# A change to a kernel

A Trainium2 kernel in raw Bass. Each change is traced through the code before it is run; then its result is given, and at the end why.

## The inputs

The reference program's inputs, by name, type and shape:

~~~text
x: float32 [4, 256, 128]
ctx_1024: float32 [4, 256, 128]
L0_xattn_Wq: float32 [128, 128]
L0_xattn_bq: float32 [128]
L0_xattn_Wk: float32 [128, 128]
L0_xattn_bk: float32 [128]
L0_xattn_Wv: float32 [128, 128]
L0_xattn_bv: float32 [128]
L0_xattn_Wo: float32 [128, 128]
L0_xattn_bo: float32 [128]
L0_ffn_W_exp: float32 [128, 512]
L0_ffn_b_exp: float32 [512]
L0_ffn_up_weights: float32 [9, 256, 2, 2]
L0_ffn_up_bias: float32 [512]
L0_ffn_down_weights: float32 [9, 256, 2, 2]
L0_ffn_W_con: float32 [512, 128]
L0_ffn_b_con: float32 [128]
L0_ffn_down_bias: float32 [128]
L1_xattn_Wq: float32 [128, 128]
L1_xattn_bq: float32 [128]
L1_xattn_Wk: float32 [128, 128]
L1_xattn_bk: float32 [128]
L1_xattn_Wv: float32 [128, 128]
L1_xattn_bv: float32 [128]
L1_xattn_Wo: float32 [128, 128]
L1_xattn_bo: float32 [128]
L1_ffn_input_ids: int32 [2, 64]
L1_ffn_gate_w: float32 [16, 128]
L1_ffn_gate_b: float32 [16]
L1_ffn_w13: float32 [16, 128, 128]
L1_ffn_w2: float32 [16, 128, 64]
L1_ffn_w13_s: float32 [128, 128]
L1_ffn_w2_s: float32 [128, 64]
~~~

## The kernel

This version passes the check below. Parts that the changes do not touch are left out, as marked.

~~~python
import concourse.bass as bass
from concourse import mybir
from contextlib import ExitStack
BATCH, SEQ, D = 4, 256, 128
TOK = BATCH * SEQ
HEADS, DH = 16, 8
PAIRS = HEADS // 2
CH = 512
NCH = TOK // CH
LAYERS = 2
UPL = 2 * BATCH
TERMS_Q = (0, 0, 0, 1, 1, 2)
TERMS_K = (0, 1, 2, 0, 1, 0)
SHIFT = DH * len(TERMS_Q)
HID = 512
BLK = HID // D
EDGE = 254
INTER = 64
EXPERTS = 16
EPAIRS = EXPERTS // 2
# ... lines 21 to 23 left out
SCALE = DH ** -0.5
EXP_LN = "natural_log_exp_and_others"
GELU = "gelu_and_others"
SILU = "silu_and_others"
BQ, BK, BO, BCON, BDOWN, BUP = 0, 2, 4, 6, 7, 8
def build_program(nc, xT, ctxT, wqkv, woq, cols, mix, bv, gate_b, wexp, wcon, eup, edn, gu, gus, w2p, w2s,
                  gwT, consts, sel, fixed, outT):
# ... lines 31 to 37 stand in the diff
        def pb(name, shape):
            return ctx.enter_context(nc.psum_tensor(name, shape, f32))
        def sem(name):
            return ctx.enter_context(nc.semaphore(name))
        eps = sb("eps", [D, 1])
        x = sb("x", [D, TOK])
        cx = sb("cx", [D, TOK])
        xn = sb("xn", [D, TOK])
        w_qkv = sb("w_qkv", [D, LAYERS, 3, D])
        w_o = sb("w_o", [D, LAYERS, 4, D])
        col = sb("col", [D, 12])
        mixc = sb("mixc", [D, 4, 2, 2, 2])
        bvb = sb("bvb", [D, LAYERS, D])
        gbb = sb("gbb", [D, EXPERTS])
        cst = sb("cst", [D, 3, D])
        selt = sb("selt", [80, EPAIRS, D], bf16)
        K = sb("K", [D, 2, PAIRS, TOK], bf16)
        Q = sb("Q", [D, PAIRS, TOK], bf16)
        V = sb("V", [D, 2 * BATCH, HEADS, 32])
        terms = sb("terms", [D, 2, 3, CH], bf16)
        rest = sb("rest", [D, 2, CH])
        P = sb("P", [D, 4, 2, 2, SEQ])
        attn = sb("attn", [D, 4, TOK])
        nm = sb("nm", [D, 2, 2, 8])
        nmT = sb("nmT", [8, 2, 2, SEQ], bf16)
# ... lines 63 to 67 left out
        w_exp = sb("w_exp", [D, BLK, D + 1])
        w_con = sb("w_con", [D, BLK, D])
        e_up = sb("e_up", [D, BLK, EDGE])
        e_dn = sb("e_dn", [D, BLK, EDGE])
        g_up = sb("g_up", [D, BLK, D + 1])
        mix_a = sb("mix_a", [D, BLK, D + 1])
        mix_b = sb("mix_b", [D, BLK, D + 1])
        w_up = sb("w_up", [D, BLK, D])
        w_dn = sb("w_dn", [D, BLK, D])
        b_up = sb("b_up", [D, BLK])
# ... lines 78 to 85 stand in the diff
        rsum = sb("rsum", [D, 2, 4])
        crest = sb("crest", [EXPERTS, CH])
        cterm = sb("cterm", [EXPERTS, 2, CH], bf16)
        combT = sb("combT", [80, 2, CH], bf16)
        gate_t = sb("gate_t", [D, 2, CH])
        prod_t = sb("prod_t", [D, 2, CH])
        hid_t = sb("hid_t", [D, 2, CH])
        SB = pb("SB", [D, 2, 2, CH])
        MB = pb("MB", [D, 2, CH])
        OB = pb("OB", [D, CH])
        GB = pb("GB", [D, CH])
        x_in = [sem(f"x_in{c}") for c in range(NCH)]
        cx_in = [sem(f"cx_in{c}") for c in range(NCH)]
        cst_in, wqkv_in, col_in, bv_in = sem("cst_in"), sem("wqkv_in"), sem("col_in"), sem("bv_in")
        ffn_in, wo_in, moe_in, fixed_in = sem("ffn_in"), sem("wo_in"), sem("moe_in"), sem("fixed_in")
        eps_set, k_zero0, k_zero1, v_ones, comb_zero = (sem(n) for n in (
# ... lines 102 to 112 stand in the diff
        fw_pool, b_built = sem("fw_pool"), sem("b_built")
        up_mm, gelu_done = sem("up_mm"), sem("gelu_done")
        comb_done, combT_done = sem("comb_done"), sem("combT_done")
        gate_mm, silu_done, prod_done, hid_done = sem("gate_mm"), sem("silu_done"), sem("prod_done"), sem("hid_done")
        hid_used, moe_added = sem("hid_used"), sem("moe_added")
        dve_self, pool_self = sem("dve_self"), sem("pool_self")
        stored = sem("stored")
        def chunk(c):
            return slice(c * CH, (c + 1) * CH)
        PROJ = [(0, 1, 0), (0, 0, 0), (0, 1, 1), (0, 0, 1), (1, 1, 0), (1, 0, 0), (1, 1, 1), (1, 0, 1)]
        NORM = [(0, 0), (0, 1), (1, 0), (2, 0), (1, 1), (2, 1), (3, 0), (3, 1)]
        def unit(U):
            l, u = divmod(U, UPL)
            return l, u // 2, u % 2
# ... lines 127 to 154 stand in the diff
            for k in range(4):
                m = maxima(later, 2 * k, 2 * k + 1) if later else []
                steps = PLAN[U, k]
                steps += m[0:1] + extra.get((k, "early"), [])
                if k == 1 and U and U not in (8, 12):
                    steps += [("weighted", U - 1, 1)]
                if k == 3:
                    steps += [("weighted", U, 0)]
                steps += m[1:]
                if k == 0 and U + 1 < UNITS and U + 1 not in (8, 12):
                    steps += [("turn", U + 1)]
                if k == 2 and U and U not in (8, 12):
                    steps += [("invert", U - 1)]
                steps += extra.get((k, "late"), [])
# ... lines 169 to 176 stand in the diff
        def do_plan(engine_steps, pair=None):
            for (U, k), steps in PLAN.items():
                if pair and U < UNITS and k >= 0:
                    pair(U, k)
                for step, *args in steps:
                    if step in engine_steps:
                        engine_steps[step](*args)
# ... lines 184 to 186 left out
        def _(pe):
            CENTRE, MEAN, EYE = (cst[:, i, :] for i in range(3))
            def mm(out, lhsT, rhs, start=True, stop=True):
                return nc.tensor.matmul(out, lhsT, rhs, start=start, stop=stop)
            def take_gb(*step):
                if gb_no:
                    pe.wait_ge(gb_read, len(gb_no))
                gb_no[step] = len(gb_no) + 1
            def centre(n):
                s, c = NORM[n]
                take_gb("centre", n)
                if s == 0:
                    pe.wait_ge(x_in[c], 16)
                    pe.wait_ge(cst_in, 16)
                mm(GB[:, :], CENTRE, x[:, chunk(c)]).then_inc(gb_made, 1)
            def average(n):
                s, c = NORM[n]
                take_gb("average", n)
                pe.wait_ge(squared, n + 1)
                mm(GB[:, :], MEAN, sq[:, c, :]).then_inc(gb_made, 1)
            def project_first_keys(c):
                if c == 0:
                    pe.wait_ge(wqkv_in, 16)
                else:
                    pe.wait_ge(k_read, 1)
                pe.wait_ge(cx_in[c], 16)
                mm(OB[:, :], w_qkv[:, 0, 1, :], cx[:, chunk(c)]).then_inc(k_projected, 1)
            def project(m):
                l, is_k, c = PROJ[m]
                take_gb("project", m)
                if not is_k:
                    pe.wait_ge(xn_done, NORM.index((2 * l, c)) + 1)
                src = cx if is_k else xn
                mm(GB[:, :], w_qkv[:, l, is_k, :], src[:, chunk(c)]).then_inc(gb_made, 1)
            def value_products(bank, l, c):
                for t in range(4):
                    at = c * CH + t * D
                    last = mm(bank[:, D * t:D * t + D], cx[:, at:at + D], w_qkv[:, l, 2, :])
                return last
            def next_values(c):
                take_gb("values", c)
                value_products(GB, 1, c).then_inc(gb_made, 1)
            def maxima(U, i):
                l, b, g = unit(U)
                k, qt = divmod(i, 2)
                p = 4 * g + k
                if i == 0 and U % 4 == 0:
                    c = b // 2
                    pe.wait_ge(stacked[PROJ.index((l, 1, c))], 2 * 16)
                    pe.wait_ge(stacked[PROJ.index((l, 0, c))], (2 + 2 * l) * 16)
                    if U == 0:
                        pe.wait_ge(fixed_in, 4 * 16)
                        pe.wait_ge(k_zero0, 2)
                    if U == 4:
                        pe.wait_ge(k_zero1, 2)
                if 8 * U + i >= 2:
                    pe.wait_ge(max_red, 8 * U + i - 1)
                elif i == 0:
                    pe.wait_ge(v_done, 2)
                q0 = b * SEQ + qt * D
                mm(MB[:, i % 2, :].rearrange("p (h s) -> p h s", h=2), Q[:, p, q0:q0 + D],
                   K[:, :, p, queries(b)]).then_inc(max_mm, 1)
            def turn(U):
                take_gb("turn", U)
                pe.wait_ge(max_red, 8 * (U + 1))
                for qt in range(2):
                    last = mm(GB[0:8, D * qt:D * qt + D], nm[:, U % 2, qt, :], EYE)
                last.then_inc(gb_made, 1)
            def scores(U, k):
# ... lines 256 to 262 stand in the diff
                    s0 = b * SEQ + kt * D
                    for hh in range(2):
                        last = mm(SB[:, i % 2, kt, hh * SEQ:(hh + 1) * SEQ], K[:, hh, 4 * g + k, s0:s0 + D],
                                  Q[:, 4 * g + k, queries(b)])
                last.then_inc(scored, 1)
            ups = []
            def weighted(U, half):
# ... lines 270 to 272 left out
                    pe.wait_ge(o_copied, U)
                    if ups:
                        pe.wait_ge(gelu_done, 3 * len(ups))
                for kt in range(2):
                    for j in range(4):
                        k, hh = 2 * half + j // 2, j % 2
                        h = 2 * (4 * g + k) + hh
# ... lines 280 to 293 stand in the diff
                    pe.wait_ge(fw_pool, 1)
                    for b in range(BLK):
                        last = mm(GB[:, D * b:D * b + D], e_up[:, b, EDGE - D:EDGE], w_exp[:, b, 0:D])
                elif step == 1:
                    for b in range(BLK):
                        last = mm(GB[:, b:b + 1], e_up[:, b, EDGE - D:EDGE], w_exp[:, b, D:D + 1])
                elif step == 2:
                    pe.wait_ge(fw_pool, 2)
                    for b in range(BLK):
                        last = mm(GB[:, D * b:D * b + D], e_dn[:, b, EDGE - D:EDGE], w_con[:, b, :])
                else:
                    pe.wait_ge(fw_pool, 3)
                    for b in range(BLK):
                        last = mm(GB[:, D * b:D * b + D], g_up[:, b, 0:D], EYE)
                last.then_inc(gb_made, 1)
            def up(c):
                take_gb("up", c)
                pe.wait_ge(xn_done, NORM.index((1, c)) + 1)
                pe.wait_ge(o_copied, up_at(c))
                for k in range(BLK):
                    if k >= 2:
                        pe.wait_ge(gelu_done, 3 * c + k - 1)
                    mm((OB, GB)[k % 2][:, :], w_up[:, k, :], xn[:, chunk(c)])\
                        .then_inc(up_mm if k < BLK - 1 else gb_made, 1)
                ups.append(c)
            def down(c):
                take_gb("down", c)
                pe.wait_ge(gelu_done, 3 * c + 3)
                for k in range(BLK):
                    last = mm(GB[:, :], w_dn[:, k, :], attn[:, k, chunk(c)], start=k == 0, stop=k == BLK - 1)
                last.then_inc(gb_made, 1)
            def router_logits(c):
                take_gb("logits", c)
                pe.wait_ge(moe_in, 7 * 16)
                pe.wait_ge(xn_done, NORM.index((3, c)) + 1)
                for t in range(4):
                    at = c * CH + t * D
                    last = mm(GB[:, 16 * t:16 * t + 16], xn[:, at:at + D], w_g[:, :])
                last.then_inc(gb_made, 1)
            def turn_weights(c):
                take_gb("comb", c)
                pe.wait_ge(comb_done, c + 1)
                for t in range(4):
                    last = mm(GB[0:16, D * t:D * t + D], route[:, 6 + c, t, :], EYE)
                last.then_inc(gb_made, 1)
            steps = {"centre": centre, "average": average, "project": project, "values": next_values,
                     "out": out_project, "fw": fw, "up": up, "down": down, "logits": router_logits,
                     "comb": turn_weights, "maximum": maxima, "turn": turn, "weighted": weighted}
# ... lines 342 to 349 stand in the diff
            for c in range(NCH):
                value_products(MB[:, c, :], 0, c).then_inc(v_mm, 1)
            pe.wait_ge(k_read, 2)
            do_plan(steps, scores)
            beside = {0: (out_project, 1, 1), 1: (centre, 7), 2: (average, 7), 3: (router_logits, 1), 6: (turn_weights, 1)}
            pe.wait_ge(exp_done, 4 * UPL * LAYERS)
            pe.wait_ge(max_red, 8 * UPL * LAYERS)
            for c in range(NCH):
                pe.wait_ge(combT_done, 2 * (c + 1))
                def down_product(e):
                    i = (EPAIRS + 1) * c + e
                    rows = D if e < EPAIRS else INTER
                    if i == 0:
                        pe.wait_ge(o_copied, UPL * LAYERS)
                    if e == 0 and c:
                        pe.wait_ge(moe_added, c)
                    if e < EPAIRS:
# ... lines 367 to 383 stand in the diff
                    if c == 0 and e in beside:
                        step, *args = beside[e]
                        step(*args)
                    if e:
                        down_product(e - 1)
# ... lines 389 to 396 stand in the diff
                    parts = ((0, 3, t), (3, 5, t[:, 0:2, :]), (5, 6, t[:, 0:1, :]))
                else:
# ... lines 399 to 406 stand in the diff
                    dst = K[64 * hh:64 * hh + SHIFT, hh, :, chunk(c)] if is_k \
                        else Q[64 * hh:64 * hh + SHIFT, :, chunk(c)]
                    src = bounce[m, :, 64 * hh:64 * hh + 64, :].rearrange("t (d p) n -> t d p n", d=DH)
                    sp.dma_start(dst, src).then_inc(stacked[m], 16)
                if l and not is_k:
                    for hh in range(2):
                        sp.dma_start(Q[64 * hh + SHIFT:64 * hh + SHIFT + 2, :, chunk(c)].bitcast(u16),
                                     fixed[1, 0:PAIRS * CH].rearrange("(p n) -> p n", p=PAIRS)
                                     .partition_broadcast(2)).then_inc(stacked[m], 16)
# ... lines 416 to 427 stand in the diff
            sp.dma_start(cx[:, chunk(1)], ctxT[:, chunk(1)]).then_inc(cx_in[1], 16)
            for hh in range(2):
                sp.dma_start(K[64 * hh + SHIFT:64 * hh + 64, hh, :, :].bitcast(u16),
                             fixed[0].rearrange("(p n) -> p n", p=PAIRS).partition_broadcast(64 - SHIFT))\
                    .then_inc(fixed_in, 16)
                sp.dma_start(Q[64 * hh + SHIFT:64 * hh + 64, :, :].bitcast(u16),
# ... lines 434 to 442 stand in the diff
            sp.wait_ge(stored, 16 * NCH)
        @block.gpsimd
        def _(pool):
            steps = [0]
            def link(ins):
# ... lines 448 to 460 stand in the diff
            nc.gpsimd.memset(V[:, :, :, DH:32], 1.0).then_inc(v_ones, 1)
# ... lines 462 to 467 stand in the diff
                at = 2 * w - 2
                old = e_up[:, :, at - w:at].unsqueeze(2).broadcast_to([D, BLK, 2, w])
                new = e_up[:, :, at:at + 2 * w].rearrange("p b (o i) -> p b o i", o=2)
                link(nc.gpsimd.tensor_tensor(new, new, old, ALU.mult))
            for s in range(1, 7):
                w = 2 ** s
                at = 2 * w - 2
                old = e_dn[:, :, at - w:at].unsqueeze(3).broadcast_to([D, BLK, w, 2])
                new = e_dn[:, :, at:at + 2 * w].rearrange("p b (i o) -> p b i o", o=2)
# ... lines 477 to 480 left out
            def mix_blocks(k, low, dst, src, n):
                s4 = src.rearrange("p (h l) n -> p h l n", h=2)
                d4 = dst.rearrange("p (h l) n -> p h l n", h=2)
                for i, t in ((0, mix_a), (1, mix_b)):
                    s = s4[:, :, i:i + 1, :] if low else s4[:, i:i + 1, :, :]
                    t4 = t[:, :, 0:n].rearrange("p (h l) n -> p h l n", h=2)
                    cc = mixc[:, k, :, :, i:i + 1].broadcast_to([D, 2, 2, n])
# ... lines 488 to 491 left out
            link(mix_blocks(2, False, w_con[:, :, :], w_con[:, :, :], D))
            mix_blocks(3, True, w_con[:, :, :], w_con[:, :, :], D).then_inc(fw_pool, 1)
            def normalise(U):
                l, b, g = unit(U)
                pool.wait_ge(o_rinv, U + 1)
                if l and U % 4 == 0:
                    pool.wait_ge(gb_read, gb_no["down", b // 2])
                nc.gpsimd.tensor_tensor(attn[:, 2 * g:2 * g + 2, queries(b)],
                                        o_raw[:, U % 2, :].rearrange("p (h q) -> p h q", h=2),
# ... lines 501 to 507 stand in the diff
            def mix_up():
                pool.wait_ge(gb_read, gb_no["fw", 1])
                pool.wait_ge(fw_pool, 2)
                link(mix_blocks(0, True, g_up[:, :, :], g_up[:, :, :], D + 1))
                mix_blocks(1, False, g_up[:, :, :], g_up[:, :, :], D + 1).then_inc(fw_pool, 1)
            def after_weighted(U, half):
# ... lines 514 to 518 left out
            do_plan({"weighted": after_weighted})
        @block.scalar
        def _(act):
            act.dma_start(cst[:, :, :], consts).then_inc(cst_in, 16)
            act.dma_start(w_qkv[:, :, :, :], wqkv).then_inc(wqkv_in, 16)
            act.dma_start(col[:, :], cols).then_inc(col_in, 16)
            def square(n):
                c = NORM[n][1]
                act.wait_ge(gb_read, gb_no["centre", n])
                nc.scalar.activation(sq[:, c, :], xn[:, chunk(c)], ACT.Square).then_inc(squared, 1)
            def rstd_of(n):
                c = NORM[n][1]
                act.wait_ge(gb_made, gb_no["average", n])
                nc.scalar.activation(rstd[:, c, :], GB[:, :], ACT.Ln, bias=eps[:, 0:1]).then_inc(gb_read, 1)
                act.wait_ge(gb_read, gb_no["average", n])
                nc.scalar.activation(rstd[:, c, :], rstd[:, c, :], ACT.Exp, scale=-0.5).then_inc(rstd_done, 1)
            def exps(U, k):
# ... lines 536 to 539 left out
                nc.scalar.activation(P[:, i % 4, :, :, :].rearrange("p k h q -> p (k h q)"),
                                     SB[:, i % 2, :, :].rearrange("p k n -> p (k n)"),
                                     ACT.Exp, scale=SCALE).then_inc(exp_done, 1)
            def invert(U):
                act.wait_ge(spread, U + 1)
                if U >= 2:
                    act.wait_ge(attn_done, U - 1)
                nc.scalar.activation(o_raw[:, U % 2, :], OB[:, :], ACT.Copy).then_inc(o_copied, 1)
# ... lines 548 to 550 left out
            def gelu(c):
                act.preload_act_table_set(GELU)
                for k in range(BLK):
                    if k < BLK - 1:
                        act.wait_ge(up_mm, 3 * c + k + 1)
                    else:
                        act.wait_ge(gb_made, gb_no["up", c])
                    nc.scalar.activation(attn[:, k, chunk(c)], (OB, GB)[k % 2][:, :], ACT.Gelu,
                                         bias=b_up[:, k:k + 1]).then_inc(gelu_done if k < BLK - 1 else gb_read, 1)
                act.preload_act_table_set(EXP_LN)
            def router_exp(c):
                act.wait_ge(gb_made, gb_no["logits", c])
                nc.scalar.activation(route[:, c, :, :], GB[:, 0:64].rearrange("p (t e) -> p t e", e=EXPERTS),
                                     ACT.Exp, scale=-1.0).then_inc(gb_read, 1)
            steps = {"centre": square, "average": rstd_of, "up": gelu, "logits": router_exp,
                     "invert": invert}
# ... lines 567 to 572 left out
            do_plan(steps, exps)
            beside = {1: (square, 7), 2: (rstd_of, 7), 3: (router_exp, 1)}
            for c in range(NCH):
                for e in range(EPAIRS + 1):
                    i = (EPAIRS + 1) * c + e
                    rows = D if e < EPAIRS else INTER
                    if i == 0:
                        act.preload_act_table_set(SILU)
# ... lines 581 to 587 stand in the diff
                            act.preload_act_table_set(EXP_LN)
                        step(*args)
                        if step == router_exp:
                            act.preload_act_table_set(SILU)
        @block.vector
        def _(dve):
            links = [0]
# ... lines 595 to 598 left out
            def split(m):
                l, is_k, c = PROJ[m]
                bank = OB if (l, is_k) == (0, 1) else GB
                bias = col[:, (BK if is_k else BQ) + l:(BK if is_k else BQ) + l + 1]
                t = terms[:, m % 2, :, :]
                r = rest[:, m % 2, :]
                if bank is OB:
                    dve.wait_ge(k_projected, c + 1)
                else:
                    dve.wait_ge(gb_made, gb_no["project", m])
# ... lines 609 to 615 stand in the diff
                    read.then_inc(k_read, 1)
                    dve.wait_ge(k_read, c + 1)
                else:
                    read.then_inc(gb_read, 1)
                    dve.wait_ge(gb_read, gb_no["project", m])
                link(nc.vector.tensor_copy(t[:, 1, :], r))
                nc.vector.tensor_tensor(t[:, 2, :], r, t[:, 1, :], ALU.subtract).then_inc(split_done, 1)
            def centred(n):
                c = NORM[n][1]
                dve.wait_ge(gb_made, gb_no["centre", n])
                nc.vector.tensor_copy(xn[:, chunk(c)], GB[:, :]).then_inc(gb_read, 1)
            def normed(n):
                c = NORM[n][1]
                dve.wait_ge(rstd_done, n + 1)
                nc.vector.tensor_tensor(xn[:, chunk(c)], xn[:, chunk(c)], rstd[:, c, :], ALU.mult).then_inc(xn_done, 1)
            def add_value_bias(l, c, bank):
                bias = bvb[:, l, :].rearrange("p (h d) -> p h d", d=DH)
                for t in range(4):
                    last = nc.vector.tensor_tensor(V[:, 4 * c + t, :, 0:DH],
                                                   bank[:, D * t:D * t + D].rearrange("p (h d) -> p h d", d=DH),
                                                   bias, ALU.add)
                return last
# ... lines 638 to 643 left out
            def next_values(c):
                dve.wait_ge(gb_made, gb_no["values", c])
                dve.wait_ge(pv_done, 2 * 4 * (c + 1))
                add_value_bias(1, c, GB).then_inc(gb_read, 1)
            def reduce(U, i):
                k, qt = divmod(i, 2)
                dve.wait_ge(max_mm, 8 * U + i + 1)
                nc.vector.tensor_reduce(nm[:, U % 2, qt, k:8:4], MB[:, i % 2, :].rearrange("p (h s) -> p h s", h=2),
                                        AX.X, ALU.max, negate=True).then_inc(max_red, 1)
# ... lines 653 to 659 stand in the diff
            def spread_sums(U):
                dve.wait_ge(pv_done, 2 * (U + 1))
                if U >= 2:
                    dve.wait_ge(attn_done, U - 1)
                nc.vector.stream_shuffle(sums[:, U % 2, :], OB[:, :], [DH] * 32).then_inc(spread, 1)
            def residual(c, bias, *step):
# ... lines 666 to 673 stand in the diff
            def fw_read(step):
                dve.wait_ge(gb_made, gb_no["fw", step])
                if step == 1:
                    dst, src = g_up[:, :, D:D + 1], GB[:, 0:BLK].unsqueeze(2)
                else:
                    dst = (g_up[:, :, 0:D], None, w_dn[:, :, :], w_up[:, :, :])[step]
                    src = GB[:, :].rearrange("p (b n) -> p b n", b=BLK)
                if step == 3:
                    nc.vector.tensor_tensor(b_dn[:, :], col[:, BCON:BCON + 1], col[:, BDOWN:BDOWN + 1], ALU.add)\
                        .then_inc(b_built, 1)
                    link(nc.vector.tensor_tensor(b_up[:, :], g_up[:, :, D:D + 1].rearrange("p b o -> p (b o)"),
                                                 col[:, BUP:BUP + BLK], ALU.add))
                nc.vector.tensor_copy(dst, src).then_inc(gb_read, 1)
# ... lines 687 to 707 left out
            def weight_terms(c):
                dve.wait_ge(gb_made, gb_no["comb", c])
# ... lines 710 to 724 left out
                routing(c)
            steps = {"centre": centred, "average": normed, "project": split, "values": next_values,
                     "out": add_attention, "fw": fw_read, "down": add_ffn, "logits": first_routing,
                     "comb": weight_terms, "maximum": reduce, "turn": split_max, "weighted": after_weighted}
            nc.vector.memset(eps[:, :], EPS).then_inc(eps_set, 1)
            for hh in range(2):
                nc.vector.memset(K[64 - 64 * hh:128 - 64 * hh, hh, :, chunk(0)].bitcast(u32), 0).then_inc(k_zero0, 1)
# ... lines 732 to 739 stand in the diff
            for c in range(NCH):
                first_values(c)
            do_plan(steps)
            beside = {0: (add_attention, 1, 1), 1: (centred, 7), 2: (normed, 7), 3: (routing, 1), 6: (weight_terms, 1)}
# ... lines 744 to 755 stand in the diff
                        nc.vector.tensor_tensor(hid_t[:, i % 2, :], MB[:, i % 2, :], prod_t[:, i % 2, :],
                                                ALU.mult).then_inc(hid_done, 1)
                    if c == 0 and e in beside:
                        step, *args = beside[e]
                        step(*args)
                dve.wait_ge(hid_used, (EPAIRS + 1) * (c + 1))
                nc.vector.tensor_tensor(x[:, chunk(c)], OB[:, :], x[:, chunk(c)], ALU.add).then_inc(moe_added, 1)
_ORDER = ["xT", "ctxT", "wqkv", "woq", "cols", "mix", "bv", "gate_b", "wexp", "wcon", "eup", "edn", "gu", "gus",
          "w2p", "w2s", "gwT", "consts", "sel", "fixed"]
def _layout(inp):
# ... lines 766 to 768 left out
    out["xT"] = f["x"].reshape(TOK, D).T
    out["ctxT"] = f["ctx_1024"].reshape(TOK, D).T
    perm = np.arange(D).reshape(PAIRS, 2, DH).transpose(1, 2, 0).reshape(-1)
    ws = []
    for l in range(LAYERS):
        q, k, v = (f[f"L{l}_xattn_W{n}"] for n in "qkv")
        if l == 0:
            q, k, v = q.T, k.T, v.T
        ws.append(np.stack([q[:, perm], k[:, perm], v], 1))
    out["wqkv"] = np.stack(ws, 1)
    wo = np.zeros((4, 32, LAYERS, 4, D), np.float32)
    for l in range(LAYERS):
        o = f[f"L{l}_xattn_Wo"]
        o = o.T if l == 0 else o
        wo[:, :DH, l] = o.reshape(4, 4, DH, D).transpose(1, 2, 0, 3)
    out["woq"] = wo.reshape(D, LAYERS, 4, D)
    vec = [f["L0_xattn_bq"][perm], f["L1_xattn_bq"][perm], f["L0_xattn_bk"][perm], f["L1_xattn_bk"][perm],
           f["L0_xattn_bo"], f["L1_xattn_bo"], f["L0_ffn_b_con"], f["L0_ffn_down_bias"]]
    vec += list(f["L0_ffn_up_bias"].reshape(BLK, D))
    out["cols"] = np.stack(vec, 1)
    up, dn = f["L0_ffn_up_weights"], f["L0_ffn_down_weights"]
    up7, dn7 = (w[7].reshape(2, D, 2, 2) for w in (up, dn))
    up8, dn8 = (w[8].reshape(2, D, 2, 2) for w in (up, dn))
    out["mix"] = np.stack([up7.transpose(1, 0, 2, 3), up8.transpose(1, 2, 0, 3),
                           dn8.transpose(1, 3, 0, 2), dn7.transpose(1, 0, 3, 2)], 1)
    out["bv"] = np.stack([f["L0_xattn_bv"], f["L1_xattn_bv"]])
    out["gate_b"] = f["L1_ffn_gate_b"]
    out["wexp"] = np.concatenate([f["L0_ffn_W_exp"].T, f["L0_ffn_b_exp"][:, None]], 1)\
        .reshape(BLK, D, D + 1).transpose(1, 0, 2)
    out["wcon"] = f["L0_ffn_W_con"].reshape(BLK, D, D).transpose(1, 0, 2)
    eu, ed = [], []
    for s in range(7):
        w = up[s].reshape(HID >> (s + 1), 2 ** s, 2, 2)
        w = w.transpose(0, 3, 2, 1).reshape(HID >> (s + 1), 2, 1, 2 ** (s + 1))
        eu.append(np.broadcast_to(w, (HID >> (s + 1), 2, 2 ** s, 2 ** (s + 1))).reshape(BLK, D, -1))
    for s in range(6, -1, -1):
        w = dn[s].reshape(BLK, 2 ** (6 - s), 2 ** s, 2, 2)
        w = w.transpose(3, 2, 0, 1, 4).reshape(1, 2 ** (s + 1), BLK, 2 ** (7 - s))
        ed.append(np.broadcast_to(w, (2 ** (6 - s), 2 ** (s + 1), BLK, 2 ** (7 - s))).reshape(D, BLK, -1))
    out["eup"] = np.concatenate(eu, 2).transpose(1, 0, 2)
# ... lines 809 to 815 stand in the diff
    eye = np.eye(D, dtype=np.float32)
    mean = np.full((D, D), 1.0 / D, np.float32)
    out["consts"] = np.stack([eye - mean, mean, eye], 1)
    sel = np.zeros((3, 32, EPAIRS, 2, INTER), np.uint16)
    for e in range(EXPERTS):
        sel[:, e, e // 2, e % 2] = 0x3F80
    out["sel"] = sel.reshape(96, EPAIRS, D)[:80]
    out["fixed"] = np.repeat(np.array([0x3F80, 0], np.uint16), PAIRS * TOK).reshape(2, PAIRS * TOK)
    return {k: np.ascontiguousarray(v) for k, v in out.items()}
def kernel(**inputs):
# ... lines 826 to 830 left out
    args = [nc.dram_tensor(n, arrays[n].shape, mybir.dt.from_np(arrays[n].dtype), kind="ExternalInput").ap()
            for n in _ORDER]
    args.append(nc.dram_tensor("outT", (D, TOK), mybir.dt.float32, kind="ExternalOutput").ap())
    build_program(nc, *args)
    r = run_bass_kernel_spmd(nc, [arrays], core_ids=[0])
    return np.ascontiguousarray(np.asarray(r.results[0]["outT"]).T).reshape(BATCH, SEQ, D)
~~~

## The check

Each version is built for the chip and then run in the instruction-level simulator with its race detector on. The run must end, and the outputs must be finite and agree with the reference within bounds. A version can fail by a data race, a semaphore race, a deadlock, NaN or inf, wrong values, a read of memory that it has not written, or a refusal by the build. The simulator fills memory that was never written with NaN and refuses most reads of bytes that still belong to an earlier tile.

## Change 1, to the kernel above

~~~diff
--- before.py
+++ after.py
@@ -31,7 +31,6 @@
     f32, bf16, u16, u32 = mybir.dt.float32, mybir.dt.bfloat16, mybir.dt.uint16, mybir.dt.uint32
     ACT, ALU, AX = mybir.ActivationFunctionType, mybir.AluOpType, mybir.AxisListType
     bounce = nc.dram_tensor("bounce", [4 * LAYERS, len(TERMS_Q), D, CH], bf16).ap()
-    shifts = nc.dram_tensor("shifts", [LAYERS * UPL, 8, 2, SEQ], bf16).ap()
     with ExitStack() as ctx:
         def sb(name, shape, dt=f32):
             return ctx.enter_context(nc.sbuf_tensor(name, shape, dt))
@@ -78,8 +77,8 @@
         b_dn = sb("b_dn", [D, 1])
         w_gu = sb("w_gu", [D, EPAIRS, 2, D])
         w_2 = sb("w_2", [D, EPAIRS, D])
-        w_gus = sb("w_gus", [D, 2, INTER])
-        w_2s = sb("w_2s", [INTER, D])
+        w_gus = sb("w_gus", [D, 2 * INTER])
+        w_2s = sb("w_2s", [D, D])
         w_g = sb("w_g", [D, EXPERTS])
         route = sb("route", [D, 8, 4, EXPERTS])
         top = sb("top", [D, 4, 8])
@@ -102,11 +101,11 @@
             "eps_set", "k_zero0", "k_zero1", "v_ones", "comb_zero"))
         gb_made, gb_read = sem("gb_made"), sem("gb_read")
         squared, rstd_done, xn_done = sem("squared"), sem("rstd_done"), sem("xn_done")
-        k_projected, k_read, split_done, bounced = (sem(n) for n in (
-            "k_projected", "k_read", "split_done", "bounced"))
+        k_projected, k_read, split_done = (sem(n) for n in ("k_projected", "k_read", "split_done"))
+        bounced = [sem(f"bounced{m}") for m in range(4 * LAYERS)]
         stacked = [sem(f"stacked{m}") for m in range(4 * LAYERS)]
         v_mm, v_done = sem("v_mm"), sem("v_done")
-        max_mm, max_red, shift_out = sem("max_mm"), sem("max_red"), sem("shift_out")
+        max_mm, max_red = sem("max_mm"), sem("max_red")
         shift_in = [sem(f"shift_in{i}") for i in range(2)]
         scored, exp_done, pv_done, spread, o_copied, o_logged, o_rinv, attn_done = (sem(n) for n in (
             "scored", "exp_done", "pv_done", "spread", "o_copied", "o_logged", "o_rinv", "attn_done"))
@@ -127,28 +126,30 @@
         def queries(b):
             return slice(b * SEQ, (b + 1) * SEQ)
         UNITS = LAYERS * UPL
+        def maxima(U, *which):
+            return [("maximum", U, i) for i in which]
         EXTRA = {
+            0: {(0, "late"): [("stack", 3)]},
             1: {(3, "late"): [("fw", 0)]},
             2: {(1, "late"): [("fw", 1)], (3, "late"): [("fw", 2)]},
             3: {(3, "late"): [("fw", 3)]},
-            4: {(0, "late"): [("project", 4)], (3, "late"): [("out", 0, 0)]},
+            4: {(0, "late"): [("project", 4), ("stack", 4)], (3, "late"): [("out", 0, 0)]},
             5: {(0, "early"): [("centre", 2)], (1, "early"): [("average", 2)], (2, "late"): [("up", 0)],
                 (3, "late"): [("down", 0)]},
-            6: {(0, "early"): [("centre", 3)], (1, "early"): [("average", 3)], (2, "late"): [("project", 5)],
+            6: {(0, "early"): [("centre", 3)], (1, "early"): [("average", 3)], (2, "late"): [("project", 5), ("stack", 5)],
                 (3, "late"): [("values", 0)]},
             8: {(0, "early"): [("centre", 4)], (1, "early"): [("average", 4)], (2, "late"): [("up", 1)],
                 (3, "late"): [("down", 1)]},
             9: {(0, "early"): [("centre", 5)], (1, "early"): [("average", 5)], (2, "late"): [("project", 7)],
                 (3, "late"): [("values", 1)]},
-            11: {(2, "late"): [("maximum", 12, i) for i in range(4)],
-                 (3, "late"): [("maximum", 12, i) for i in range(4, 8)] + [("turn", 12)]},
+            10: {(0, "late"): [("stack", 7)]},
+            11: {(0, "late"): maxima(12, 0, 1, 2, 3), (1, "late"): maxima(12, 4, 5, 6, 7) + [("turn", 12)],
+                 (2, "late"): maxima(13, 0, 1, 2, 3), (3, "late"): maxima(13, 4, 5, 6, 7)},
             12: {(2, "late"): [("out", 1, 0)]},
             13: {(0, "early"): [("centre", 6)], (1, "early"): [("average", 6)], (2, "late"): [("logits", 0)]},
             14: {(2, "late"): [("comb", 0)]},
         }
         PLAN = {(U, k): [] for U in range(UNITS + 1) for k in range(-1, 4)}
-        def maxima(U, *which):
-            return [("maximum", U, i) for i in which]
         for U in range(UNITS):
             extra = EXTRA.get(U, {})
             later = U + 2 if U + 2 < UNITS and U + 2 not in (8, 9, 12, 13) else None
@@ -169,8 +170,10 @@
         ALL = range(8)
         PLAN[0, -1] = maxima(0, *ALL) + [("turn", 0)] + maxima(1, *ALL)
         PLAN[8, -1] = [("weighted", 7, 1), ("invert", 7), ("project", 6)] + maxima(8, *ALL) + \
-            [("turn", 8), ("out", 0, 1)] + maxima(9, *ALL)
-        PLAN[12, -1] = [("weighted", 11, 1), ("invert", 11)] + maxima(13, *ALL)
+            [("turn", 8)] + maxima(9, 0, 1) + [("out", 0, 1, (0,))] + maxima(9, 2) + [("out", 0, 1, (1,))] + \
+            maxima(9, 3) + [("out", 0, 1, (2,))] + maxima(9, 4) + [("out", 0, 1, (3,)), ("stack", 6)] + \
+            maxima(9, 5, 6, 7)
+        PLAN[12, -1] = [("weighted", 11, 1), ("invert", 11)]
         PLAN[UNITS, -1] = [("weighted", UNITS - 1, 1), ("invert", UNITS - 1)]
         def up_at(c):
             return next(point[0] for point, steps in PLAN.items() if ("up", c) in steps)
@@ -256,7 +259,7 @@
                 l, b, g = unit(U)
                 i = 4 * U + k
                 if k == 0:
-                    pe.wait_ge(shift_in[U % 2], 32 * (U // 2 + 1))
+                    pe.wait_ge(shift_in[U % 2], 64 * (U // 2 + 1))
                 if i >= 2:
                     pe.wait_ge(exp_done, i - 1)
                 for kt in range(2):
@@ -280,14 +283,16 @@
                         last = mm(OB[32 * j:32 * j + 32, half * SEQ:(half + 1) * SEQ], V[:, 2 * b + kt, h, :],
                                   P[:, (4 * U + k) % 4, kt, hh, :], start=kt == 0, stop=kt == 1)
                 last.then_inc(pv_done, 1)
-            def out_project(l, c):
-                take_gb("out", l, c)
-                pe.wait_ge(attn_done, UPL * l + 4 * c + 4)
-                if l == 0 and c == 0:
-                    pe.wait_ge(wo_in, 16)
-                for i in range(4):
+            def out_project(l, c, parts=range(4)):
+                for i in parts:
+                    if i == 0:
+                        take_gb("out", l, c)
+                        pe.wait_ge(attn_done, UPL * l + 4 * c + 4)
+                        if l == 0 and c == 0:
+                            pe.wait_ge(wo_in, 16)
                     last = mm(GB[:, :], w_o[:, l, i, :], attn[:, i, chunk(c)], start=i == 0, stop=i == 3)
-                last.then_inc(gb_made, 1)
+                    if i == 3:
+                        last.then_inc(gb_made, 1)
             def fw(step):
                 take_gb("fw", step)
                 if step == 0:
@@ -342,8 +347,8 @@
             centre(0)
             project_first_keys(0)
             average(0)
+            project(1)
             centre(1)
-            project(1)
             average(1)
             project_first_keys(1)
             project(3)
@@ -367,17 +372,16 @@
                         pe.wait_ge(hid_done, EPAIRS * c + e + 1)
                     else:
                         pe.wait_ge(prod_done, i + 1)
-                    w = w_2[:, e, :] if e < EPAIRS else w_2s[:, :]
-                    mm(OB[:, :], w, hid_t[0:rows, i % 2, :], start=e == 0, stop=e == EPAIRS).then_inc(hid_used, 1)
+                    w = w_2[:, e, :] if e < EPAIRS else w_2s[INTER:D, :]
+                    mm(OB[:, :], w, hid_t[D - rows:D, i % 2, :], start=e == 0, stop=e == EPAIRS).then_inc(hid_used, 1)
                 for e in range(EPAIRS + 1):
                     i = (EPAIRS + 1) * c + e
-                    rows = D if e < EPAIRS else INTER
                     if i >= 2:
                         pe.wait_ge(prod_done, i - 1)
                         pe.wait_ge(hid_done, EPAIRS * c + e - 1 if e else EPAIRS * c)
-                    for j in range(2):
-                        w = w_gu[:, e, j, :] if e < EPAIRS else w_gus[:, j, :]
-                        last = mm(SB[0:rows, i % 2, j, :], w, xn[:, chunk(c)])
+                    for j in range(2 if e < EPAIRS else 1):
+                        w = w_gu[:, e, j, :] if e < EPAIRS else w_gus[:, :]
+                        last = mm(SB[:, i % 2, j, :], w, xn[:, chunk(c)])
                     if e < EPAIRS:
                         last = mm(MB[:, i % 2, :], selt[:, e, :], combT[:, c, :])
                     last.then_inc(gate_mm, 1)
@@ -389,8 +393,8 @@
                 down_product(EPAIRS)
         @block.sync
         def _(sp):
-            def stack(m):
-                l, is_k, c = PROJ[m]
+            def send_terms(m):
+                is_k = PROJ[m][1]
                 sp.wait_ge(split_done, m + 1)
                 t = terms[:, m % 2, :, :]
                 if is_k:
@@ -399,8 +403,10 @@
                     parts = ((0, 3, t[:, 0:1, :].broadcast_to([D, 3, CH])),
                              (3, 5, t[:, 1:2, :].broadcast_to([D, 2, CH])), (5, 6, t[:, 2:3, :]))
                 for t0, t1, src in parts:
-                    sp.dma_start(bounce[m, t0:t1, :, :].rearrange("t r n -> r t n"), src).then_inc(bounced, 16)
-                sp.wait_ge(bounced, 48 * (m + 1))
+                    sp.dma_start(bounce[m, t0:t1, :, :].rearrange("t r n -> r t n"), src).then_inc(bounced[m], 16)
+            def stack(m):
+                l, is_k, c = PROJ[m]
+                sp.wait_ge(bounced[m], 48)
                 if l:
                     sp.wait_ge(scored, 4 * 4 * (c + 1))
                 for hh in range(2):
@@ -416,12 +422,11 @@
             def shift_rows(U):
                 l, b, g = unit(U)
                 sp.wait_ge(gb_read, gb_no["turn", U])
-                sp.dma_start(shifts[U], nmT[:, U % 2, :, :]).then_inc(shift_out, 16)
-                sp.wait_ge(shift_out, 16 * (U + 1))
                 for hh in range(2):
-                    sp.dma_start(Q[64 * hh + SHIFT:64 * hh + SHIFT + 2, 4 * g:4 * g + 4, queries(b)],
-                                 shifts[U, 4 * hh:4 * hh + 4, :, :].rearrange("k i q -> i k q"))\
-                        .then_inc(shift_in[U % 2], 16)
+                    for t in range(2):
+                        row = 64 * hh + SHIFT + t
+                        sp.dma_start(Q[row:row + 1, 4 * g:4 * g + 4, queries(b)], nmT[4 * hh:4 * hh + 4, U % 2, t, :])\
+                            .then_inc(shift_in[U % 2], 16)
             sp.dma_start(x[:, chunk(0)], xT[:, chunk(0)]).then_inc(x_in[0], 16)
             sp.dma_start(cx[:, chunk(0)], ctxT[:, chunk(0)]).then_inc(cx_in[0], 16)
             sp.dma_start(x[:, chunk(1)], xT[:, chunk(1)]).then_inc(x_in[1], 16)
@@ -434,9 +439,14 @@
                              fixed[1].rearrange("(p n) -> p n", p=PAIRS).partition_broadcast(64 - SHIFT))\
                     .then_inc(fixed_in, 16)
             sp.dma_start(bvb[:, :, :], bv.rearrange("l d -> (l d)").partition_broadcast(D)).then_inc(bv_in, 16)
-            for m in range(4):
-                stack(m)
-            do_plan({"project": stack, "turn": shift_rows})
+            send_terms(0)
+            send_terms(1)
+            stack(0)
+            stack(1)
+            send_terms(2)
+            stack(2)
+            send_terms(3)
+            do_plan({"project": send_terms, "stack": stack, "turn": shift_rows})
             for c in range(NCH):
                 sp.wait_ge(moe_added, c + 1)
                 sp.dma_start(outT[:, chunk(c)], x[:, chunk(c)]).then_inc(stored, 16)
@@ -448,13 +458,6 @@
                 steps[0] += 1
                 ins.then_inc(pool_self, 1)
                 pool.wait_ge(pool_self, steps[0])
-            for c in range(NCH):
-                pool.wait_ge(x_in[c], 16)
-                pool.wait_ge(cx_in[c], 16)
-            for dst, src in ((e_up[:, :, :], eup), (e_dn[:, :, :], edn), (mixc[:, :, :, :, :], mix),
-                             (w_exp[:, :, :], wexp), (w_con[:, :, :], wcon)):
-                pool.dma_start(dst, src).then_inc(ffn_in, 16)
-            pool.dma_start(w_o[:, :, :, :], woq).then_inc(wo_in, 16)
             for hh in range(2):
                 nc.gpsimd.memset(K[64 - 64 * hh:128 - 64 * hh, hh, :, chunk(1)].bitcast(u32), 0).then_inc(k_zero1, 1)
                 pool.wait_ge(k_zero1, hh + 1)
@@ -462,6 +465,11 @@
             pool.wait_ge(v_ones, 1)
             nc.gpsimd.memset(combT[:, :, :].bitcast(u32), 0).then_inc(comb_zero, 1)
             pool.wait_ge(comb_zero, 1)
+            pool.wait_ge(stacked[1], 2 * 16)
+            for dst, src in ((e_up[:, :, :], eup), (e_dn[:, :, :], edn), (mixc[:, :, :, :, :], mix),
+                             (w_exp[:, :, :], wexp), (w_con[:, :, :], wcon)):
+                pool.dma_start(dst, src).then_inc(ffn_in, 16)
+            pool.dma_start(w_o[:, :, :, :], woq).then_inc(wo_in, 16)
             pool.wait_ge(ffn_in, 5 * 16)
             for s in range(1, 7):
                 w = 2 ** s
@@ -501,7 +509,7 @@
                                         rinv[:, U % 2, :].rearrange("p (h q) -> p h q", h=2),
                                         ALU.mult).then_inc(attn_done, 1)
             def load_experts():
-                for dst, src in ((w_gu[:, :, :, :], gu), (w_2[:, :, :], w2p), (w_gus[:, :, :], gus), (w_2s[:, :], w2s),
+                for dst, src in ((w_gu[:, :, :, :], gu), (w_2[:, :, :], w2p), (w_gus[:, :], gus), (w_2s[INTER:D, :], w2s),
                                  (w_g[:, :], gwT), (selt[:, :, :].bitcast(u16), sel),
                                  (gbb[:, :], gate_b.partition_broadcast(D))):
                     pool.dma_start(dst, src).then_inc(moe_in, 16)
@@ -581,7 +589,7 @@
                     act.wait_ge(gate_mm, i + 1)
                     if i >= 2:
                         act.wait_ge(prod_done, i - 1)
-                    nc.scalar.activation(gate_t[0:rows, i % 2, :], SB[0:rows, i % 2, 0, :], ACT.Silu).then_inc(silu_done, 1)
+                    nc.scalar.activation(gate_t[D - rows:D, i % 2, :], SB[0:rows, i % 2, 0, :], ACT.Silu).then_inc(silu_done, 1)
                     if c == 0 and e in beside:
                         step, *args = beside[e]
                         if step == rstd_of:
@@ -609,7 +617,7 @@
                 if m == 0:
                     dve.wait_ge(col_in, 16)
                 if m >= 2:
-                    dve.wait_ge(bounced, 48 * (m - 1))
+                    dve.wait_ge(bounced[m - 2], 48)
                 link(nc.vector.tensor_scalar(t[:, 0, :], bank[:, :], bias, None, ALU.add))
                 read = nc.vector.scalar_tensor_tensor(r, bank[:, :], bias, t[:, 0, :], ALU.add, ALU.subtract)
                 if bank is OB:
@@ -653,7 +661,7 @@
             def split_max(U):
                 dve.wait_ge(gb_made, gb_no["turn", U])
                 if U >= 2:
-                    dve.wait_ge(shift_out, 16 * (U - 1))
+                    dve.wait_ge(shift_in[U % 2], 64 * (U // 2))
                 link(nc.vector.tensor_copy(nmT[:, U % 2, 0, :], GB[0:8, 0:SEQ]))
                 nc.vector.tensor_tensor(nmT[:, U % 2, 1, :], GB[0:8, 0:SEQ], nmT[:, U % 2, 0, :],
                                         ALU.subtract).then_inc(gb_read, 1)
@@ -666,8 +674,9 @@
                 dve.wait_ge(gb_made, gb_no[step])
                 nc.vector.scalar_tensor_tensor(x[:, chunk(c)], GB[:, :], bias, x[:, chunk(c)],
                                                ALU.add, ALU.add).then_inc(gb_read, 1)
-            def add_attention(l, c):
-                residual(c, col[:, BO + l:BO + l + 1], "out", l, c)
+            def add_attention(l, c, parts=(3,)):
+                if 3 in parts:
+                    residual(c, col[:, BO + l:BO + l + 1], "out", l, c)
             def add_ffn(c):
                 dve.wait_ge(b_built, 1)
                 residual(c, b_dn[:, 0:1], "down", c)
@@ -732,8 +741,8 @@
             centred(0)
             split(0)
             normed(0)
+            split(1)
             centred(1)
-            split(1)
             normed(1)
             split(2)
             split(3)
@@ -744,12 +753,12 @@
             for c in range(NCH):
                 for e in range(EPAIRS + 1):
                     i = (EPAIRS + 1) * c + e
-                    rows = D if e < EPAIRS else INTER
                     dve.wait_ge(silu_done, i + 1)
                     if i >= 2:
                         dve.wait_ge(hid_used, i - 1)
-                    dst = prod_t if e < EPAIRS else hid_t
-                    nc.vector.tensor_tensor(dst[0:rows, i % 2, :], SB[0:rows, i % 2, 1, :], gate_t[0:rows, i % 2, :],
+                    rows = slice(0 if e < EPAIRS else INTER, D)
+                    dst, j = (prod_t, 1) if e < EPAIRS else (hid_t, 0)
+                    nc.vector.tensor_tensor(dst[rows, i % 2, :], SB[rows, i % 2, j, :], gate_t[rows, i % 2, :],
                                             ALU.mult).then_inc(prod_done, 1)
                     if e < EPAIRS:
                         dve.wait_ge(prod_done, i + 1)
@@ -809,7 +818,7 @@
     out["edn"] = np.concatenate(ed, 2)
     w13 = f["L1_ffn_w13"].reshape(EPAIRS, 2, 2, INTER, D)
     out["gu"] = w13.transpose(4, 0, 2, 1, 3).reshape(D, EPAIRS, 2, D)
-    out["gus"] = f["L1_ffn_w13_s"].reshape(2, INTER, D).transpose(2, 0, 1)
+    out["gus"] = f["L1_ffn_w13_s"].T
     out["w2p"] = f["L1_ffn_w2"].reshape(EPAIRS, 2, D, INTER).transpose(1, 3, 0, 2).reshape(D, EPAIRS, D)
     out["w2s"] = f["L1_ffn_w2_s"].T
     out["gwT"] = f["L1_ffn_gate_w"].T
~~~

### Trace

1. Hunks in diff order.
- `shifts` DRAM tensor removed.
- `w_gus` becomes [D, 128]; `w_2s` becomes [D, D].
- `bounced` becomes eight semaphores; `shift_out` removed.
- `EXTRA`: `stack` steps added; maxima 12/13 and turn 12 in unit 11. `maxima` moved up.
- `PLAN[8,-1]`: `out` in four parts between maxima(9); `PLAN[12,-1]` loses maxima(13).
- PE: `shift_in` threshold 64; `out_project(parts)`; project(1) before centre(1); shared expert in one matmul, with `w_2s[INTER:D]`.
- SP: `send_terms`/`stack` split; `shift_rows` direct SBUF to SBUF; startup order.
- Pool: loads moved after the memsets behind `stacked[1]`; expert load destinations.
- ACT: Silu output at `gate_t[D - rows:D]`.
- DVE: `bounced[m - 2]`; `shift_in` wait; `add_attention(parts)`; split(1) before centred(1); shared rows 64:128.
- Host: `gus` is a plain transpose.

2. Bounce path. `send_terms(m)` waits `split_done` m+1 and issues three DMAs, 3*16 = 48 on `bounced[m]`. `stack(m)` waits 48 before it reads DRAM. Each semaphore serves one m, so no other DMA can fill the count. Slot `terms[:, m % 2]` is rewritten by `split(m)` only after `bounced[m - 2]` reaches 48. m=2 waits `bounced[0]`, m=7 waits `bounced[5]`. `rest` slot m%2 is safe through the same chain, since those DMAs follow `split_done`. `stack` never reads `terms`, so its later position leaves no hazard.

3. Does the startup order close a cycle? SP runs send 0, send 1, stack 0, stack 1, send 2, stack 2, send 3. Send 1 needs split(1), which needs project(1), which needs `xn_done` 1 from normed(0). PE: centre 0 (GB 1), average 0 (2), project 1 (3), centre 1 (4). DVE: centred 0, split 0, normed 0, split 1, centred 1. Centre 1 waits `gb_read` 3, supplied by split(1). The ACT startup calls are left out, but the old centre(1) already needed average 0 read, so rstd_of(0) had to precede square(1) there too. No step of this chain needs a stack. split(2) needs `bounced[0]`, already sent. It completes.

4. Later stacks. SP plan: turn 0; in unit 0 turn 1 then stack 3. maximum(4,0), in unit 2, waits `stacked[2]` and `stacked[3]`. Stack 4 is queued in unit 4 and stack 5 in unit 6; maximum(8,0) waits 32 on `stacked[4]` and 64 on `stacked[5]`. Stack 6 is in `PLAN[8,-1]` and stack 7 in unit 10 after turn 11; maximum(12,0) in unit 11 waits 32 and 64. Layer 1 stacks wait `scored` 16 for c=0 (units 0..3) and 32 for c=1 (units 0..7), so K and Q of layer 0 have been read. The zeroing of Q shift rows in stack(7) lands before maximum(12,0), hence before turn 12. All eight are sent once and stacked once.

5. Maxima order. The counters demand 8U+i in sequence. Unit 9 emits 11; unit 10 none (12 is excluded); unit 11 emits 12 then 13; unit 12 emits 14. No duplicate or gap. Can reduce(13) overwrite `nm[:, 1]` before turn(11) has read it? Turn(11) is in unit 10, earlier on PE, and the Trainium skill's TensorE page says matmuls complete in program order; reduce waits `max_mm`. Closed. Turn 12 waits 104, then maxima 13 run; turn 13 in unit 12 waits 112. shift_rows(12) writes Q pairs 0..3 of batch 2, while maxima(13) read pairs 4..7: disjoint.

6. Direct shift rows. Each call issues four DMAs: 64 per unit. For unit U there are U//2 earlier users of the parity, so `64 * (U // 2)` in split_max releases the slot: U=2 waits 64, U=12 waits 384, U=15 waits 448. `scores` waits `64 * (U // 2 + 1)`: 64 at U=0, 512 at U=15. shift_rows(U) follows split_max(U), which waited out U-2, so increments never mix. Turn(U+2) comes in unit U+1 on PE, after scores(U,0) waited; for 12 that is unit 11, after scores(10,0).

7. Data of those DMAs. Partitions 4hh..4hh+3 of `nmT` hold pairs 0..3 for half hh (`k:8:4` in reduce). Destination row 64hh+48+t takes term t, pairs 4g..4g+3, 256 queries. The old path put i on partition and k on pair: the same placement. Source is [4, 256], destination [1, 4, 256], both 1024 elements walked in pair then query order. Partitions are in dim 0 on both sides, as the SBUF page asks. Does the builder want equal ranks? A leading size-1 dim is the only difference. It remains a small risk.

8. Split out projection. Part 0 calls `take_gb`, waits `attn_done` 8, starts the group with start=True; parts 1..3 accumulate; part 3 posts `gb_made`. Between them only maxima(9) run, on MB, a different bank. The PSUM page says `first_mm` clears only its own bank, so GB bits survive. No turn or other GB user lies between. DVE acts only for `(3,)`; the defaults serve ("out",0,0), ("out",1,0) and the `beside` entries. Progress: after part 3, maximum(9,5) waits reduce(9,3), ahead of the residual on DVE. centre(4) in unit 8 takes GB after the residual's `gb_read`. attn chunk 1 is rewritten by up(1), whose GB turn is later.

9. Shared expert. `w_gus` [128,128] gives gate on partitions 0..63 and up on 64..127 of `SB[:, i % 2, 0]`. `.T` gives columns 0..63 gate, as the old reshape did. Silu reads SB[0:64] and writes gate_t[64:128], both starts quadrant aligned. DVE reads SB[64:128, i%2, 0] and gate_t[64:128], writes hid_t[64:128], after `silu_done`; ACT and DVE therefore do not meet in that bank. PE overwrites the slot only after `prod_done`. One PSUM input only.

10. The down product uses `w_2s[64:128]` and `hid_t[64:128]`, K=64 from partition 64: both operands on the same row start. w2s is [64,128], loaded to exactly those rows and covered by `moe_in` 7*16. Rows 0:64 of `w_2s` are never read. Could it meet the e=7 full-array product in OB as a different row tile? The skill reports collisions for tiles of one tiling mode; here a 128-row matmul precedes, with SB and other matmuls and a `prod_done` wait around it. For e<8, D-rows = 0. `rows` is still set in `down_product`, in ACT, and newly in DVE before use.

11. Pool. The memsets need no inputs. `stacked[1]` reaches 32 from two DMAs of stack(1), which depends on nothing of Pool's. The dropped `x_in`/`cx_in` waits guarded no printed Pool read. The five loads still reach `ffn_in` 80 before use, and `wo_in` is still raised.

12. Space: `w_gus` and `w_2s` keep 512 bytes per partition. Semaphores grow by six net, with roughly eighty in use.

13. Weighing: no fault found. The riskiest new access is the SBUF to SBUF write of Q shift rows with slot reuse in `nmT`; `dve.wait_ge(shift_in[U % 2], 64 * (U // 2))` closes it. The residue is the rank difference in step 7 and the partition-64 operands. The forecast is a pass.

Verdict before the run: it passes the check (chance of passing: 85 in 100).

### Result

The version passed the check.

## Why change 1 passed

A near version failed with a semaphore race:

~~~text
SemaphoreRace: SP (I-1362) waits for semaphore $125 bounced >= 48, which can be met by SP (I-1354) (incremented it to 16), SP (I-1355) (incremented it to 32), SP (I-1356) (incremented it to 48) and also by SP (I-1358) (incremented it to 64), SP (I-1359) (incremented it to 80), SP (I-1360) (incremented it to 96): on hardware the wait may pass after either.
~~~

From that version to this one:

~~~diff
--- before.py
+++ after.py
@@ -102,6 +102,6 @@
         gb_made, gb_read = sem("gb_made"), sem("gb_read")
         squared, rstd_done, xn_done = sem("squared"), sem("rstd_done"), sem("xn_done")
-        k_projected, k_read, split_done, bounced = (sem(n) for n in (
-            "k_projected", "k_read", "split_done", "bounced"))
+        k_projected, k_read, split_done = (sem(n) for n in ("k_projected", "k_read", "split_done"))
+        bounced = [sem(f"bounced{m}") for m in range(4 * LAYERS)]
         stacked = [sem(f"stacked{m}") for m in range(4 * LAYERS)]
         v_mm, v_done = sem("v_mm"), sem("v_done")
@@ -404,8 +404,8 @@
                              (3, 5, t[:, 1:2, :].broadcast_to([D, 2, CH])), (5, 6, t[:, 2:3, :]))
                 for t0, t1, src in parts:
-                    sp.dma_start(bounce[m, t0:t1, :, :].rearrange("t r n -> r t n"), src).then_inc(bounced, 16)
+                    sp.dma_start(bounce[m, t0:t1, :, :].rearrange("t r n -> r t n"), src).then_inc(bounced[m], 16)
             def stack(m):
                 l, is_k, c = PROJ[m]
-                sp.wait_ge(bounced, 48 * (m + 1))
+                sp.wait_ge(bounced[m], 48)
                 if l:
                     sp.wait_ge(scored, 4 * 4 * (c + 1))
@@ -618,5 +618,5 @@
                     dve.wait_ge(col_in, 16)
                 if m >= 2:
-                    dve.wait_ge(bounced, 48 * (m - 1))
+                    dve.wait_ge(bounced[m - 2], 48)
                 link(nc.vector.tensor_scalar(t[:, 0, :], bank[:, :], bias, None, ALU.add))
                 read = nc.vector.scalar_tensor_tensor(r, bank[:, :], bias, t[:, 0, :], ALU.add, ALU.subtract)
~~~

The new startup order issues `send_terms(0)` and `send_terms(1)` before `stack(0)`, so six DMAs can be in flight when SP first waits on `bounced`. The rule comes from the message and from the Trainium skill's DMA page: DMAs in flight together must not share a semaphore when a wait has to tell some of them from the others, because each adds up to 16 engine increments that land in no fixed order.

The near version kept one `bounced`. The three DMAs of m=0 raise it to 48 and the three of m=1 to 96. The wait `48 * (m + 1)` of `stack(0)`, I-1362, asks for 48, which I-1358 to I-1360 can help to reach while I-1354 to I-1356 are unfinished. `stack(0)` could then read `bounce[0]` too early. DVE's `48 * (m - 1)`, guarding `terms[:, m % 2]`, rested on the same count.

Here `.then_inc(bounced[m], 16)` gives each m its own semaphore. It gets exactly three increments of 16, so `sp.wait_ge(bounced[m], 48)` means all three landed, and `bounced[m - 2]` releases the slot.

The original kernel also had one shared semaphore. It was protected there because `stack(m)` issued its three DMAs and waited at once for `48 * (m + 1)`, so none of m+1's could be in flight.

The trace in hindsight. The forecast was right. Step 2 decided it: "Each semaphore serves one m, so no other DMA can fill the count."

Step 6 is false for unit 8 in "Turn(U+2) comes in unit U+1": `("turn", 8)` stands in `PLAN[8, -1]`, which is later and still after scores(6,0), so the conclusion holds. Step 10 misleads in "with SB and other matmuls" around the product: `down_product(7)` follows the e=8 `SB` matmul, and `down_product(EPAIRS)` comes directly after the loop, with the `prod_done` wait but no matmul between the two `OB` products. Step 12 is false in "roughly eighty in use": the printed list gives 70.

Step 3 rested on left-out ACT startup lines. The pass settles step 7's rank doubt for the build and simulator. Whether the chip minds the row start of 64 in step 10 is not run.

To carry over. When issuing is split from waiting so that a second group of DMAs starts before the first is awaited, check that each group in flight that a wait must tell from the others has its own semaphore, and that its wait equals that semaphore's full count up to and including that group.
